# A change to a kernel

A Trainium2 kernel in raw Bass. Each change is traced through the code before it is run; then its result is given, and at the end why.

## The inputs

From the reference program:

~~~python
kernel_name = 'mk_adaln_d1_jaxref_r8_2581e8'
~~~

The reference program's inputs, by name, type and shape:

~~~text
L0_attn_x: float32 [16, 512, 128]
L0_attn_Wq: float32 [128, 128]
L0_attn_bq: float32 [128]
L0_attn_Wk: float32 [128, 128]
L0_attn_bk: float32 [128]
L0_attn_Wv: float32 [128, 128]
L0_attn_bv: float32 [128]
L0_attn_Wo: float32 [128, 128]
L0_attn_bo: float32 [128]
L0_attn_ln_g: float32 [128]
L0_attn_ln_b: float32 [128]
L0_ffn_router_w: float32 [128, 8]
L0_ffn_w_in: float32 [8, 128, 128]
L0_ffn_b_in: float32 [8, 128]
L0_ffn_w_out: float32 [8, 128, 128]
L0_ffn_b_out: float32 [8, 128]
L0_c: float32 [16, 128]
L0_wmod: float32 [128, 768]
~~~

## The kernel

This version passes the check below. Parts that the changes do not touch are left out, as marked.

~~~python
from contextlib import ExitStack
import concourse.bass as bass
from concourse import mybir
F32 = mybir.dt.float32
F32R = mybir.dt.float32r
ALU = mybir.AluOpType
ACT = mybir.ActivationFunctionType
AX = mybir.AxisListType
P = 128
LN_EPS = 1e-5
# ... lines 11 to 22 stand in the diff
    with ExitStack() as ctx:
        def sb(name, shape, dt=F32):
            return ctx.enter_context(nc.sbuf_tensor(name, shape, dt))
        def sem(name):
            return ctx.enter_context(nc.semaphore(name))
# ... lines 28 to 38 left out
        NROW = NE + 3
        rows = sb("rows", [NROW, P])
        cols = sb("cols", [P, NROW])
# ... lines 42 to 50 left out
        win_hi = sb("win_hi", [P, NE, P], F32R)
        win_lo = sb("win_lo", [P, NE, P], F32R)
        wout = sb("wout", [P, NE, P])
# ... lines 54 to 61 stand in the diff
        wmod_sb = sb("wmod_sb", [P, NMOD, P])
        modT = sb("modT", [P, NB, 5])
        gsign_b = sb("gsign_b", [P, NB])
        gabs_b = sb("gabs_b", [P, NB])
        gsign_a = sb("gsign_a", [NB, P])
        gabs_a = sb("gabs_a", [NB, P])
        ga_rows = sb("ga_rows", [NB, 2, P])
        lnb_bc = sb("lnb_bc", [P, NB])
        attn_const = sb("attn_const", [NB, P])
        gates = sb("gates", [P, NB, 2, P])
        x_all = sb("x_all", [P, NB, T, P])
# ... lines 73 to 94 left out
        qT = sb("qT", [P, NTOK])
        v_sb = sb("v_sb", [P, T, P])
# ... lines 97 to 100 left out
        s3 = sb("s3", [P, P])
        outT = sb("outT", [P, NTOK])
        sq = sb("sq", [P, NTOK])
        wog = sb("wog", [P, P])
        ve_o = sb("ve_o", [P, T])
        rstd_o = sb("rstd_o", [P, T])
        st2 = sb("st2", [P, T, 6])
        mv2 = sb("mv2", [P, T, 2])
# ... lines 109 to 115 stand in the diff
        lg = sb("lg", [P, T, NE])
        top = sb("top", [P, T, 8])
        top2 = sb("top2", [P, T, 8])
        lg_cut = sb("lg_cut", [P, T, NE])
        lshift = sb("lshift", [P, T, NE])
        elg = sb("elg", [P, T, NE])
        esum = sb("esum", [P, T])
# ... lines 123 to 170 stand in the diff
        block = ctx.enter_context(nc.Block())
# ... lines 172 to 197 stand in the diff
            pool.memset(top2[:, :, :], 3.0e38).then_inc(s["const_set"], 1)
            pool.wait_ge(s["const_set"], 1)
            pool.affine_select(out=ident[:, :], in_=ident[:, :], compare_op=ALU.not_equal, fill=1.0, base=0,
                               pattern=[[-1, P]], channel_multiplier=1).then_inc(s["const_ready"], 1)
            pool.wait_ge(s["const_set"], 2)
# ... lines 203 to 223 stand in the diff
                pool.tensor_tensor(wog[:, :], wo_gain[:, :], gates[:, n, 0, :], ALU.mult).then_inc(s["wog_ready"], 1)
            def q_norm(n):
                pool.wait_ge(s["qinv_ready"], n + 1)
                pool.tensor_tensor(qn[:, :, :], eq[:, :, :], qinv[:, :].unsqueeze(2).to_broadcast([P, T * HEADS, HEAD_DIM]),
                                   ALU.mult).then_inc(s["qn_ready"], 1)
            def rstd_O(n):
                pool.wait_ge(s["veo_done"], n + 1)
                pool.tensor_tensor(rstd_o[:, :], ve_o[:, :], neg_half[:, :], ALU.pow).then_inc(s["rstdo_ready"], 1)
            def rstd_B(n):
# ... lines 233 to 257 stand in the diff
            la, lb = s["loads_a"], s["loads_b"]
            act.dma_start(c_sb[:, :], c).then_inc(la, DMA)
            act.dma_start(wmod_sb[:, :, :], wmod.rearrange("k (j c) -> k j c", j=NMOD)).then_inc(la, DMA)
            for j, wt in enumerate((Wq, Wv, Wk, Wo)):
                act.dma_start(w_nat[:, j, :], wt).then_inc(la, DMA)
            act.dma_start(rows[0:NE, :], b_in).then_inc(la, DMA)
            for j, r in enumerate((bk, ln_g, ln_b)):
                act.dma_start(rows[NE + j:NE + j + 1, :], r.rearrange("(a n) -> a n", a=1)).then_inc(la, DMA)
            act.dma_start(bo_bc[:, :], bo.rearrange("(a n) -> a n", a=1).to_broadcast([NB, P])).then_inc(la, DMA)
            act.dma_start(bv_mask[:, :], bv.rearrange("(a n) -> a n", a=1).to_broadcast([P, P])).then_inc(la, DMA)
# ... lines 268 to 282 left out
            def h_evac(n):
                act.wait_ge(s["hT_done"], n + 1)
                act.wait_ge(s["modA_ready"], n + 1)
                act.activation(h[:, :], pA[:, :], ACT.Identity, bias=modA[:, 1:2], scale=modA[:, 0:1]).then_inc(s["h_ready"], 1)
                act.activation(h_hi[:, :], pA[:, :], ACT.Identity, bias=modA[:, 1:2], scale=modA[:, 0:1]).then_inc(s["hhi_ready"], 1)
            def h2_evac(n, par):
                act.wait_ge(s["h2T_done"], n + 1)
                act.wait_ge(s["modB_ready"], n + 1)
                act.activation(h2[:, :], pB[:, :], ACT.Identity, bias=modB[:, par, 1:2], scale=modB[:, par, 0:1]).then_inc(s["h2_ready"], 1)
                act.activation(h2_hi[:, par, :], pB[:, :], ACT.Identity, bias=modB[:, par, 1:2], scale=modB[:, par, 0:1]).then_inc(s["h2hi_ready"], 1)
            def exp_k(n):
                act.wait_ge(s["kshift_ready"], n + 1)
                act.activation(ekT[:, :], pA[:, :], ACT.Exp, bias=kshift[:, 0:1], accum_out=ksum[:, :]).then_inc(s["ek_exp"], 1)
            def exp_q(n):
                act.wait_ge(s["qs_ready"], n + 1)
                act.activation(eq[:, :, :], qs[:, :, :], ACT.Exp).then_inc(s["eq_ready"], 1)
# ... lines 299 to 301 left out
            def ek_evac(n):
                act.wait_ge(s["ekT_done"], n + 1)
                act.activation(ek[:, :, :].rearrange("p t c -> p (t c)"), pA[:, :], ACT.Copy).then_inc(s["ek_ready"], 1)
# ... lines 305 to 359 stand in the diff
            mm = pe.matmul
            pe.wait_ge(s["const_ready"], 1)
            pe.wait_ge(s["loads_a"], DMA * LOADS_A)
            for j in range(4):
                pe.transpose(pQT[:, j * P:(j + 1) * P], w_nat[:, j, :], ident[:, :]).then_inc(s["tr_w"], 1)
            pe.transpose(pA[:, 0:NROW], rows[:, :], ident[0:NROW, 0:NROW]).then_inc(s["tr_small"], 1)
            pe.wait_ge(s["silu_ready"], 1)
            pe.transpose(pH[:, 0, 0:NB], silu_c[:, :], ident[0:NB, 0:NB]).then_inc(s["tr_small"], 1)
            pe.wait_ge(s["cols_ready"], 3)
            for i, j in enumerate((1, 0, 4, 3, 5)):
                mm(pB[:, i * NB:(i + 1) * NB], wmod_sb[:, j, :], silu_cT[:, :], start=True, stop=True)
# ... lines 371 to 380 stand in the diff
            def kT(n):
                pe.wait_ge(s["hlo_ready"], n + 1)
                mm(pA[:, :], wk_hi[:, :], h_hi[:, :], start=True, stop=False)
# ... lines 384 to 390 stand in the diff
                    o = pQV[:, t, :, :].rearrange("p a c -> p (a c)")
                    ts = slice(t * P, (t + 1) * P)
                    mm(o, h_hi[:, ts], hi, start=True, stop=False)
                    mm(o, h_hi[:, ts], lo, start=False, stop=False)
                    mm(pQV[:, t, 0, :], bq_ones[:, :], bq_pad[:, :], start=False, stop=False)
                    i = mm(o, h_lo[:, ts], hi, start=False, stop=True)
                i.then_inc(s["qv_done"], 1)
            def ek_back(n):
                pe.wait_ge(s["ek_exp"], n + 1)
                for t in range(T):
                    i = pe.transpose(pA[:, t * P:(t + 1) * P], ekT[:, t * P:(t + 1) * P], ident[:, :])
                i.then_inc(s["ekT_done"], 1)
            def q_turn(n):
                pe.wait_ge(s["v_ready"], n + 1)
                pe.wait_ge(s["qn_ready"], n + 1)
                qf = qn[:, :, :].rearrange("p a d -> p (a d)")
                for t in range(T):
                    i = pe.transpose(pQT[:, t * P:(t + 1) * P], qf[:, t * P:(t + 1) * P], ident[:, :])
                i.then_inc(s["qT_done"], 1)
# ... lines 410 to 424 stand in the diff
            def project(n):
# ... lines 426 to 436 stand in the diff
                i.then_inc(s["h2T_done"], 1)
            def logits(n):
                pe.wait_ge(s["h2hi_ready"], n + 1)
                for t in range(T):
                    i = mm(pB[:, t * NE:(t + 1) * NE], h2[:, t * P:(t + 1) * P], rw[:, :], start=True, stop=True)
# ... lines 442 to 447 stand in the diff
            def hidden(b, par, e):
                if e == 0:
                    pe.wait_ge(s["h2lo_ready"], b + 1)
                w(pe, "gelu_done", NE * b + e - 1)
                o = pH[:, e % 2, :]
# ... lines 453 to 534 stand in the diff
            dve.memset(bq_pad[:, :].bitcast(F32), 0.0)
            dve.memset(bq_ones32[:, :], 0.0)
            dve.memset(bout_hi[:, :].bitcast(F32), 0.0)
            dve.memset(bout_lo[:, :].bitcast(F32), 0.0).then_inc(s["prep_v"], 1)
            dve.wait_ge(s["prep_v"], 1)
            dve.memset(bq_ones32[0:1, :], 1.0)
            dve.memset(bq_ones32[32:33, :], 1.0).then_inc(s["prep_v"], 1)
            dve.wait_ge(s["prep_v"], 2)
            dve.tensor_copy(bq_ones[:, :], bq_ones32[:, :]).then_inc(s["prep_w"], 1)
# ... lines 544 to 552 left out
            dve.tensor_tensor(wk_lo[:, :], pQT[:, 2 * P:3 * P], wk_hi[:, :].bitcast(F32), ALU.subtract).then_inc(s["prep_w"], 1)
            dve.tensor_scalar(wo_gain[:, :], woT[:, :], cols[:, NE + 1:NE + 2], None, ALU.mult).then_inc(s["prep_c"], 1)
# ... lines 555 to 557 left out
                dve.tensor_scalar(modT[:, :, i], pmod[:, i, :], plus, None, ALU.add).then_inc(s["prep_mod"], 1)
            def hold_gate(sign, mag, src, dst, done):
                dve.tensor_scalar(sign, src, 0.0, 2.0, ALU.is_ge, ALU.mult)
                dve.tensor_copy(mag, src).then_inc(s["prep_v"], 1)
                hold_gate.count += 1
                dve.wait_ge(s["prep_v"], hold_gate.count)
                dve.scalar_tensor_tensor(out=mag, in0=mag, scalar=-1.0, in1=src, op0=ALU.mult, op1=ALU.max).then_inc(s["prep_v"], 1)
                hold_gate.count += 1
                dve.wait_ge(s["prep_v"], hold_gate.count)
                dve.tensor_scalar(mag, mag, GATE_MIN, None, ALU.max).then_inc(s["prep_v"], 1)
                hold_gate.count += 1
                dve.wait_ge(s["prep_v"], hold_gate.count)
                dve.scalar_tensor_tensor(out=dst, in0=sign, scalar=-1.0, in1=mag, op0=ALU.add, op1=ALU.mult).then_inc(s[done], 1)
            hold_gate.count = 2
            hold_gate(gsign_b[:, :], gabs_b[:, :], pmod[:, 4, :], modT[:, :, 4], "prep_mod")
            hold_gate(gsign_a[:, :], gabs_a[:, :], pY[0:NB, 0:P], ga_rows[:, 0, :], "rows_ready")
# ... lines 574 to 583 stand in the diff
            dve.tensor_copy(bout_hi[0:2 * NE, :], bout_ld[:, :]).then_inc(s["prep_v"], 1)
            dve.wait_ge(s["prep_v"], hold_gate.count + 1)
            dve.tensor_tensor(bq_pad[32:33, :], bq_ld[32:33, :], bq_tmp[32:33, :].bitcast(F32), ALU.subtract).then_inc(s["prep_w"], 1)
            dve.tensor_tensor(bout_lo[0:2 * NE, :], bout_ld[:, :], bout_hi[0:2 * NE, :].bitcast(F32), ALU.subtract).then_inc(s["prep_w"], 1)
            dve.wait_ge(s["w_hi_ready"], 4)
            dve.tensor_tensor(win_lo[:, :, :], win[:, :, :], win_hi[:, :, :].bitcast(F32), ALU.subtract).then_inc(s["prep_w"], 1)
            dve.wait_ge(s["prep_b"], 1)
            def x_here(n):
                dve.wait_ge(s["x_loaded"], DMA * (n + 1))
            def ln1_stats(n):
                for t in range(T):
                    dve.bn_stats(st1[:, t, :], x_all[:, n, t, :]).then_inc(s["st1_done"], 1)
            def ln1_stats_here(n):
                dve.wait_ge(s["st1_done"], T * n + T)
            def ln1_var(n):
                for t in range(T):
                    dve.bn_aggr(mv1[:, t, :], st1[:, t, :]).then_inc(s["mv1_done"], 1)
                dve.wait_ge(s["mv1_done"], T * n + T)
                dve.tensor_scalar(ve1[:, :], mv1[:, :, 1], LN_EPS, None, ALU.add).then_inc(s["ve1_done"], 1)
            def ln1_apply(n):
                dve.wait_ge(s["rstd1_ready"], n + 1)
                w(dve, "hT_done", n)
                for t in range(T):
                    dve.tensor_scalar(xn1[:, t, :], x_all[:, n, t, :], mv1[:, t, 0:1], rstd1[:, t:t + 1],
                                      ALU.subtract, ALU.mult).then_inc(s["xn1_ready"], 1)
            def h_low(n):
                dve.wait_ge(s["hhi_ready"], n + 1)
                dve.tensor_tensor(h_lo[:, :], h[:, :], h_hi[:, :].bitcast(F32), ALU.subtract).then_inc(s["hlo_ready"], 1)
            def k_max(n):
                dve.wait_ge(s["kT_done"], n + 1)
                dve.tensor_reduce(kmax[:, :], pA[:, :], AX.X, ALU.max).then_inc(s["kmax_done"], 1)
                dve.wait_ge(s["kmax_done"], n + 1)
                dve.tensor_tensor(kbmax[:, :], kmax[:, :], cols[:, NE:NE + 1], ALU.add).then_inc(s["kbmax_done"], 1)
                dve.wait_ge(s["kbmax_done"], n + 1)
                dve.tensor_tensor(kshift[:, :], cols[:, NE:NE + 1], kbmax[:, :], ALU.subtract).then_inc(s["kshift_ready"], 1)
# ... lines 619 to 625 stand in the diff
                                  ALU.subtract).then_inc(s["qs_ready"], 1)
            def q_sum(n):
                dve.wait_ge(s["eq_ready"], n + 1)
                dve.tensor_reduce(qsum[:, :], eq[:, :, :], AX.X, ALU.add).then_inc(s["qsum_done"], 1)
                dve.wait_ge(s["qsum_done"], n + 1)
                dve.reciprocal(qinv[:, :], qsum[:, :]).then_inc(s["qinv_ready"], 1)
            def k_inv(n):
                dve.wait_ge(s["ek_exp"], n + 1)
                dve.reciprocal(kinv[:, :], ksum[:, :]).then_inc(s["kinv_ready"], 1)
            def state_out(n):
# ... lines 636 to 643 left out
                dve.tensor_scalar(smean[:, :], srow[:, :], -1.0 / C, None, ALU.mult).then_inc(s["smean_done"], 1)
                dve.wait_ge(s["smean_done"], n + 1)
                dve.tensor_scalar(s3[:, :], s2[:, :], smean[:, 0:1], None, ALU.add).then_inc(s["s_ready"], 1)
            def out_var(n):
                dve.wait_ge(s["ssq_done"], n + 1)
                dve.tensor_scalar(ve_o[:, :], pSSQ, 1.0 / C, LN_EPS, ALU.mult, ALU.add).then_inc(s["veo_done"], 1)
            def residual1(n):
                dve.wait_ge(s["wo_done"], n + 1)
# ... lines 652 to 658 stand in the diff
            def ln2_stats(n):
                for t in range(T):
                    dve.bn_stats(st2[:, t, :], x_all[:, n, t, :]).then_inc(s["st2_done"], 1)
            def ln2_stats_here(n):
                dve.wait_ge(s["st2_done"], T * n + T)
# ... lines 664 to 668 left out
            def ln2_apply(n):
                dve.wait_ge(s["rstd2_ready"], n + 1)
                w(dve, "h2T_done", n)
                for t in range(T):
                    dve.tensor_scalar(xn2[:, t, :], x_all[:, n, t, :], mv2[:, t, 0:1], rstd2[:, t:t + 1],
                                      ALU.subtract, ALU.mult).then_inc(s["xn2_ready"], 1)
# ... lines 675 to 679 left out
                dve.tensor_copy(lg[:, :, :].rearrange("p t e -> p (t e)"), pB[:, 0:T * NE]).then_inc(s["lg_ready"], 1)
# ... lines 681 to 690 left out
            def gates_out(n):
                dve.wait_ge(s["cut_done"], T * n + T)
                dve.tensor_tensor(chosen[:, :, :], lg[:, :, :], lg_cut[:, :, :], ALU.not_equal).then_inc(s["chosen_done"], 1)
                dve.wait_ge(s["elg_ready"], n + 1)
                dve.tensor_reduce(esum[:, :], elg[:, :, :], AX.X, ALU.add).then_inc(s["esum_done"], 1)
                dve.wait_ge(s["chosen_done"], n + 1)
                dve.tensor_tensor(echosen[:, :, :], elg[:, :, :], chosen[:, :, :], ALU.mult).then_inc(s["echosen_done"], 1)
# ... lines 698 to 779 stand in the diff
        "L0_ffn_b_out", "L0_c", "L0_wmod"]
def kernel(**inputs):
# ... lines 782 to 785 left out
    arrays, args = {}, []
    for name in _INS:
        a = np.ascontiguousarray(inputs[name])
        arrays[f"in_{name}"] = a
        args.append(nc.dram_tensor(f"in_{name}", a.shape, mybir.dt.from_np(a.dtype), kind="ExternalInput").ap())
# ... lines 791 to 796 stand in the diff
~~~

## The check

Each version is built for the chip and then run in the instruction-level simulator with its race detector on. The run must end, and the outputs must be finite and agree with the reference within bounds. A version can fail by a data race, a semaphore race, a deadlock, NaN or inf, wrong values, a read of memory that it has not written, or a refusal by the build. The simulator fills memory that was never written with NaN and refuses most reads of bytes that still belong to an earlier tile. The race detector takes semaphore waits and drains, with what follows from them, as order. Queue order serves between TensorE's matmuls and transposes, except in the row-tile case below; on another engine it does not order a compute instruction's write after an earlier compute instruction's read, whatever the distance. It also counts as data races, when nothing orders them, two engines on one PSUM bank and 32-partition quadrant, reads included; two matmuls from different row tiles of one tiling mode into one bank and quadrant; and two Pool instructions in which different Q7 cores both read or both write the same 16 partitions, the cores being counted from each operand's start partition. A wait on an engine's compute instruction covers its earlier compute instructions. Most reads of SBUF or PSUM bytes last written under another tensor's name are refused, padding included.

## Change 1, to the kernel above

~~~diff
--- before.py
+++ after.py
@@ -11,12 +11,15 @@
 GATE_MIN = 0.25
 HEAD_DIM = 8
 DMA = 16
-def adaln_block(nc, x, Wq, bq, Wk, bk, Wv, bv, Wo, bo, ln_g, ln_b, router_w, w_in, b_in, w_out, b_out, c, wmod, out, gate_scratch):
+def adaln_block(nc, x, Wq, bq, Wk, bk, Wv, bv, Wo, bo, ln_g, ln_b, router_w, w_in, b_in, w_out, b_out, c, wmod, out, gate_scratch, route_scratch):
     NB, NTOK, C = x.shape
     T = NTOK // P
     NE = router_w.shape[1]
     HEADS = C // HEAD_DIM
     NMOD = wmod.shape[1] // C
+    ROW = 32
+    U = 4
+    PARTS = 4
     assert C == P and NTOK == 512 and NE == 8 and w_in.shape[2] == P and NMOD == 6
     x_v = x.rearrange("b (p t) c -> b p (t c)", t=T)
     out_v = out.rearrange("b (p t) c -> b p (t c)", t=T)
@@ -54,8 +57,6 @@
         bout_ld = sb("bout_ld", [2 * NE, P])
         bout_hi = sb("bout_hi", [P, P], F32R)
         bout_lo = sb("bout_lo", [P, P], F32R)
-        sel32 = sb("sel32", [P, NE, P])
-        sel = sb("sel", [P, NE, P], F32R)
         c_sb = sb("c_sb", [NB, P])
         silu_c = sb("silu_c", [NB, P])
         silu_cT = sb("silu_cT", [P, NB])
@@ -109,7 +110,8 @@
         ve2 = sb("ve2", [P, T])
         rstd2 = sb("rstd2", [P, T])
         xn2 = sb("xn2", [P, T, P])
-        modB = sb("modB", [P, 2, 3])
+        modB = sb("modB", [P, 2, 2])
+        modG = sb("modG", [P, 2, 1])
         h2 = sb("h2", [P, NTOK])
         h2_hi = sb("h2_hi", [P, 2, NTOK], F32R)
         h2_lo = sb("h2_lo", [P, 2, NTOK], F32R)
@@ -123,48 +125,49 @@
         einv = sb("einv", [P, T])
         chosen = sb("chosen", [P, T, NE])
         echosen = sb("echosen", [P, T, NE])
-        gate = sb("gate", [P, T, NE])
         gate_hi = sb("gate_hi", [P, T, NE], F32R)
         gate2 = sb("gate2", [P, T, P])
         gateT = sb("gateT", [P, 2, NTOK], F32R)
-        u = sb("u", [P, 2, NTOK])
-        v = sb("v", [P, 2, NTOK])
+        gate_rows = sb("gate_rows", [ROW + NE, NTOK])
+        gate_bc = sb("gate_bc", [P, 2, NE, NTOK])
+        u = sb("u", [P, U, NTOK])
+        v = sb("v", [P, U, NTOK])
         yg = sb("yg", [P, NTOK])
         pH = ctx.enter_context(nc.psum_tensor("pH", [P, 2, NTOK], F32))
-        pG = ctx.enter_context(nc.psum_tensor("pG", [P, NTOK], F32))
+        pC = ctx.enter_context(nc.psum_tensor("pC", [P, NTOK], F32))
         pY = ctx.enter_context(nc.psum_tensor("pY", [P, NTOK], F32))
         pB = ctx.enter_context(nc.psum_tensor("pB", [P, NTOK], F32))
         pQV = ctx.enter_context(nc.psum_tensor("pQV", [P, T, 2, P], F32))
         pA = ctx.enter_context(nc.psum_tensor("pA", [P, NTOK], F32))
         pQV_flat = pQV[:, :, :, :].rearrange("p t w c -> p (t w c)")
         pQT = pQV_flat[:, 0:NTOK]
-        pS = pQV_flat[:, NTOK:NTOK + P]
-        pSSQ = pQV_flat[:, NTOK + P:NTOK + P + T]
+        pS = pC[:, 0:P]
+        pSSQ = pB[:, T * NE:T * NE + T]
         q_view = pQV[:, :, 0, :].rearrange("p t (h d) -> p t h d", d=HEAD_DIM)
         s = {n: sem(n) for n in (
             "x_loaded loads_a loads_b const_set const_ready silu_ready tr_w tr_small cols_ready w_hi_ready prep_w mm_mod prep_mod "
-            "mm_const rows_ready gates_stored gates_loaded prep_v prep_b prep_c sel_ready "
+            "mm_const rows_ready gates_stored gates_loaded prep_v prep_b prep_c  "
             "st1_done mv1_done ve1_done rstd1_ready xn1_ready "
             "hT_done modA_ready h_ready hhi_ready hlo_ready kT_done kmax_done kbmax_done kshift_ready ek_exp kinv_ready qv_done qmax_done qs_ready v_ready "
             "eq_ready qsum_done qinv_ready qn_ready ekT_done ek_ready qT_done qT_ready state_done s1_done s2_done smean_done s_ready out_done "
             "outT_ready sq_ready ssq_done veo_done rstdo_ready xg_ready wog_ready wo_done x1_ready st2_done mv2_done ve2_done rstd2_ready xn2_ready "
             "modB_ready h2T_done h2_ready h2hi_ready h2lo_ready logits_done lg_ready top_done top2_done cut_done lshift_ready elg_ready "
             "esum_done einv_done chosen_done echosen_done gate_done ghi_done gate2_ready gateT_done gateT_ready "
-            "mm1_done gelu_done pg_done v_done mm2_done yg_ready yT_done out_ready stored"
+            "gf_ready row_stored part0 part1 part2 part3 modG_ready mm1_done gelu_done v_done mm2_done yg_ready yT_done out_ready stored"
         ).split()}
         def w(eng, name, value):
             if not (isinstance(value, int) and value <= 0):
                 eng.wait_ge(s[name], value)
         LOADS_A = 12
         LOADS_B = 7
-        N_FULL = NB - 3
+        N_FULL = NB - 4
         def run(eng, step):
-            for b in (-3, -2, -1, 0):
+            for b in (-4, -3, -2, -1, 0):
                 step(b, b % 2)
-            with eng.Fori(1, N_FULL - 1, 2) as i:
+            with eng.Fori(1, N_FULL - 2, 2) as i:
                 step(i, 1)
                 step(i + 1, 0)
-            for b in range(N_FULL, NB + 1):
+            for b in range(N_FULL - 1, NB + 1):
                 step(b, b % 2)
         def has(b, stage):
             return not isinstance(b, int) or 0 <= b + stage < NB
@@ -172,26 +175,37 @@
         @block.sync
         def _(sp):
             sp.dma_start(x_all[:, 0, :, :], x_v[0]).then_inc(s["x_loaded"], DMA)
-            for n in (1, 2):
-                sp.wait_ge(s["x_loaded"], DMA * n)
-                sp.dma_start(x_all[:, n, :, :], x_v[n]).then_inc(s["x_loaded"], DMA)
-            sp.wait_ge(s["rows_ready"], 3)
-            sp.dma_start(gate_scratch, ga_rows[:, :, :].rearrange("b w c -> b (w c)")).then_inc(s["gates_stored"], DMA)
-            sp.wait_ge(s["gates_stored"], DMA)
-            sp.dma_start(gates[:, :, :, :].rearrange("p b w c -> p (b w c)"),
-                         gate_scratch.rearrange("(a b) n -> a (b n)", a=1).to_broadcast([P, NB * 2 * P])).then_inc(s["gates_loaded"], DMA)
-            with sp.Fori(3, NB) as i:
-                sp.wait_ge(s["x_loaded"], DMA * i)
-                sp.dma_start(x_all[:, i, :, :], x_v[i]).then_inc(s["x_loaded"], DMA)
-            with sp.Fori(0, NB) as i:
-                sp.wait_ge(s["out_ready"], i + 1)
-                sp.dma_start(out_v[i], x_all[:, i, :, :]).then_inc(s["stored"], DMA)
+            def spread_mod_gates():
+                sp.wait_ge(s["rows_ready"], 3)
+                sp.dma_start(gate_scratch, ga_rows[:, :, :].rearrange("b w c -> b (w c)")).then_inc(s["gates_stored"], DMA)
+                sp.wait_ge(s["gates_stored"], DMA)
+                sp.dma_start(gates[:, :, :, :].rearrange("p b w c -> p (b w c)"),
+                             gate_scratch.rearrange("(a b) n -> a (b n)", a=1).to_broadcast([P, NB * 2 * P])).then_inc(s["gates_loaded"], DMA)
+            def step(b, par):
+                nxt = (par + 1) % 2
+                if has(b, 5):
+                    sp.wait_ge(s["x_loaded"], DMA * (b + 5))
+                    sp.dma_start(x_all[:, b + 5, :, :], x_v[b + 5]).then_inc(s["x_loaded"], DMA)
+                if isinstance(b, int) and b == -3:
+                    spread_mod_gates()
+                if has(b, -1):
+                    sp.wait_ge(s["out_ready"], b)
+                    sp.dma_start(out_v[b - 1], x_all[:, b - 1, :, :]).then_inc(s["stored"], DMA)
+                if has(b, 1):
+                    sp.wait_ge(s["gf_ready"], b + 2)
+                    sp.dma_start(route_scratch[nxt], gate_rows[ROW:ROW + NE, :]).then_inc(s["row_stored"], DMA)
+                    sp.wait_ge(s["row_stored"], DMA * (b + 2))
+                    for j in range(PARTS):
+                        es = slice(j * NE // PARTS, (j + 1) * NE // PARTS)
+                        sp.dma_start(gate_bc[:, nxt, es, :].rearrange("p e n -> p (e n)"),
+                                     route_scratch[nxt, es, :].rearrange("(a e) n -> a (e n)", a=1).to_broadcast([P, NE // PARTS * NTOK])
+                                     ).then_inc(s[f"part{j}"], DMA)
+            run(sp, step)
             sp.wait_ge(s["stored"], DMA * NB)
         @block.gpsimd
         def _(pool):
             pool.memset(ident[:, :], 0.0).then_inc(s["const_set"], 1)
             pool.memset(blockmask[:, :], 1.0).then_inc(s["const_set"], 1)
-            pool.memset(sel32[:, :, :], 0.0).then_inc(s["const_set"], 1)
             pool.memset(neg_half[:, :], -0.5)
             pool.memset(ones_col[:, :], 1.0)
             pool.memset(gate2[:, :, :], 0.0)
@@ -203,21 +217,20 @@
             bm = blockmask[:, :].rearrange("p (h d) -> p h d", d=HEAD_DIM)
             pool.affine_select(out=bm, in_=bm, compare_op=ALU.is_ge, fill=0.0, base=0,
                                pattern=[[-HEAD_DIM, HEADS], [0, HEAD_DIM]], channel_multiplier=1).then_inc(s["const_set"], 1)
-            pool.wait_ge(s["const_set"], 5)
+            pool.wait_ge(s["const_set"], 4)
             pool.affine_select(out=bm, in_=bm, compare_op=ALU.is_ge, fill=0.0, base=HEAD_DIM - 1,
                                pattern=[[HEAD_DIM, HEADS], [0, HEAD_DIM]], channel_multiplier=-1).then_inc(s["const_ready"], 1)
-            pool.affine_select(out=sel32[:, :, :], in_=sel32[:, :, :], compare_op=ALU.not_equal, fill=1.0, base=0,
-                               pattern=[[-1, NE], [0, P]], channel_multiplier=1).then_inc(s["const_set"], 1)
-            pool.wait_ge(s["const_set"], 6)
-            pool.affine_select(out=sel32[:, :, :], in_=sel32[:, :, :], compare_op=ALU.not_equal, fill=1.0, base=-NE,
-                               pattern=[[-1, NE], [0, P]], channel_multiplier=1).then_inc(s["const_ready"], 1)
             def rstd_L(n):
                 pool.wait_ge(s["ve1_done"], n + 1)
                 pool.tensor_tensor(rstd1[:, :], ve1[:, :], neg_half[:, :], ALU.pow).then_inc(s["rstd1_ready"], 1)
             def mod_A(n):
                 pool.tensor_copy(modA[:, :], modT[:, n, 0:2]).then_inc(s["modA_ready"], 1)
             def mod_B(n, par):
-                pool.tensor_copy(modB[:, par, :], modT[:, n, 2:5]).then_inc(s["modB_ready"], 1)
+                w(pool, "h2hi_ready", n - 1)
+                pool.tensor_copy(modB[:, par, :], modT[:, n, 2:4]).then_inc(s["modB_ready"], 1)
+            def mod_G(b, par):
+                w(pool, "yg_ready", b - 1)
+                pool.tensor_copy(modG[:, par, :], modT[:, b, 4:5]).then_inc(s["modG_ready"], 1)
             def gated_const(n):
                 pool.tensor_tensor(x_all[:, n, :, :], x_all[:, n, :, :],
                                    gates[:, n, 1, :].unsqueeze(1).to_broadcast([P, T, P]), ALU.add).then_inc(s["xg_ready"], 1)
@@ -233,25 +246,29 @@
                 pool.wait_ge(s["ve2_done"], n + 1)
                 pool.tensor_tensor(rstd2[:, :], ve2[:, :], neg_half[:, :], ALU.pow).then_inc(s["rstd2_ready"], 1)
             def step(b, par):
+                if isinstance(b, int) and b == -3:
+                    pool.wait_ge(s["prep_mod"], 5)
                 if isinstance(b, int) and b == -2:
-                    pool.wait_ge(s["prep_mod"], 5)
                     pool.wait_ge(s["gates_loaded"], DMA)
                     pool.wait_ge(s["prep_c"], 1)
-                if has(b, 1) and has(b, 1):
-                    w(pool, "out_ready", b)
+                if has(b, 1):
                     mod_B(b + 1, (par + 1) % 2)
+                if has(b, 0):
+                    mod_G(b, par)
+                if has(b, 3):
+                    w(pool, "hhi_ready", b + 3)
+                    mod_A(b + 3)
                 if has(b, 2):
-                    w(pool, "hhi_ready", b + 2)
-                    mod_A(b + 2)
                     pool.wait_ge(s["xn1_ready"], T * (b + 3))
                     w(pool, "wo_done", b + 2)
                     gated_const(b + 2)
-                    q_norm(b + 2)
+                    rstd_O(b + 2)
                 if has(b, 3):
-                    rstd_L(b + 3)
+                    q_norm(b + 3)
                 if has(b, 2):
-                    rstd_O(b + 2)
                     rstd_B(b + 2)
+                if has(b, 4):
+                    rstd_L(b + 4)
             run(pool, step)
         @block.scalar
         def _(act):
@@ -305,55 +322,62 @@
             def qT_evac(n):
                 act.wait_ge(s["qT_done"], n + 1)
                 act.activation(qT[:, :], pQT, ACT.Copy).then_inc(s["qT_ready"], 1)
+            def v_evac(n):
+                act.wait_ge(s["qs_ready"], n + 1)
+                act.activation(v_sb[:, :, :], pQV[:, :, 1, :], ACT.Copy).then_inc(s["v_ready"], 1)
             def outT_evac(n):
                 act.wait_ge(s["out_done"], n + 1)
-                act.activation(sq[:, :], pA[:, :], ACT.Square).then_inc(s["sq_ready"], 1)
-                act.activation(outT[:, :], pA[:, :], ACT.Copy).then_inc(s["outT_ready"], 1)
+                act.activation(sq[:, :], pC[:, :], ACT.Square).then_inc(s["sq_ready"], 1)
+                act.activation(outT[:, :], pC[:, :], ACT.Copy).then_inc(s["outT_ready"], 1)
             def gateT_evac(n, par):
                 act.wait_ge(s["gateT_done"], n + 1)
+                w(act, "row_stored", DMA * n)
+                act.activation(gate_rows[ROW:ROW + NE, :], pB[ROW:ROW + NE, :], ACT.Copy).then_inc(s["gf_ready"], 1)
                 act.activation(gateT[:, par, :], pB[:, :], ACT.Copy).then_inc(s["gateT_ready"], 1)
             def gelu(b, e):
                 act.wait_ge(s["mm1_done"], NE * b + e + 1)
-                w(act, "v_done", NE * b + e - 1)
-                act.activation(u[:, e % 2, :], pH[:, e % 2, :], ACT.Gelu_apprx_tanh, bias=cols[:, e:e + 1]).then_inc(s["gelu_done"], 1)
+                w(act, "v_done", NE * b + e - U + 1)
+                act.activation(u[:, e % U, :], pH[:, e % 2, :], ACT.Gelu_apprx_tanh, bias=cols[:, e:e + 1]).then_inc(s["gelu_done"], 1)
             def y_gate(b, par):
                 act.wait_ge(s["mm2_done"], NE * (b + 1))
-                act.activation(yg[:, :], pY[:, :], ACT.Copy, scale=modB[:, par, 2:3]).then_inc(s["yg_ready"], 1)
+                act.wait_ge(s["modG_ready"], b + 1)
+                act.activation(yg[:, :], pY[:, :], ACT.Copy, scale=modG[:, par, 0:1]).then_inc(s["yg_ready"], 1)
             def step(b, par):
-                M, B, A = has(b, 0), has(b, 1), has(b, 2)
+                M, B, A2, A1 = has(b, 0), has(b, 1), has(b, 2), has(b, 3)
+                nxt = (par + 1) % 2
+                if M:
+                    gelu(b, 0)
+                if A1:
+                    h_evac(b + 3)
+                if B:
+                    h2_evac(b + 1, nxt)
+                if M:
+                    gelu(b, 1)
                 if has(b, -1):
-                    y_gate(b - 1, (par + 1) % 2)
-                if M:
-                    gelu(b, 0)
-                if A:
-                    h_evac(b + 2)
-                if M:
-                    gelu(b, 1)
-                if B:
-                    h2_evac(b + 1, (par + 1) % 2)
+                    y_gate(b - 1, nxt)
                 if M:
                     gelu(b, 2)
                     gelu(b, 3)
-                if A:
-                    exp_k(b + 2)
-                    exp_q(b + 2)
+                if A2:
+                    outT_evac(b + 2)
                 if B:
                     exp_router(b + 1)
-                if A:
-                    ek_evac(b + 2)
+                if A1:
+                    exp_k(b + 3)
+                    exp_q(b + 3)
+                    v_evac(b + 3)
                 if M:
                     gelu(b, 4)
-                if A:
-                    qT_evac(b + 2)
-                if M:
                     gelu(b, 5)
-                if B:
-                    gateT_evac(b + 1, (par + 1) % 2)
-                if A:
-                    outT_evac(b + 2)
+                if A1:
+                    ek_evac(b + 3)
                 if M:
                     gelu(b, 6)
                     gelu(b, 7)
+                if A1:
+                    qT_evac(b + 3)
+                if B:
+                    gateT_evac(b + 1, nxt)
             run(act, step)
         @block.tensor
         def _(pe):
@@ -371,10 +395,10 @@
             mm(pY[0:NB, 0:P], silu_cT[:, :], wmod_sb[:, 2, :], start=True, stop=True)
             pe.wait_ge(s["w_hi_ready"], 3)
             mm(pY[0:NB, P:2 * P], lnb_bc[:, :], woT[:, :], start=True, stop=True).then_inc(s["mm_mod"], 1)
-            pe.wait_ge(s["prep_w"], 8)
+            pe.wait_ge(s["prep_w"], 7)
             def hT(n):
                 pe.wait_ge(s["xn1_ready"], T * (n + 1))
-                w(pe, "outT_ready", n)
+                w(pe, "ek_ready", n)
                 for t in range(T):
                     i = pe.transpose(pA[:, t * P:(t + 1) * P], xn1[:, t, :], ident[:, :])
                 i.then_inc(s["hT_done"], 1)
@@ -384,7 +408,7 @@
                 mm(pA[:, :], wk_lo[:, :], h_hi[:, :], start=False, stop=False)
                 mm(pA[:, :], wk_hi[:, :], h_lo[:, :], start=False, stop=True).then_inc(s["kT_done"], 1)
             def qv(n):
-                w(pe, "x1_ready", T * n)
+                w(pe, "qT_ready", n)
                 hi = wqv_hi[:, :, :].rearrange("p a c -> p (a c)")
                 lo = wqv_lo[:, :, :].rearrange("p a c -> p (a c)")
                 for t in range(T):
@@ -410,15 +434,18 @@
             def state(n):
                 pe.wait_ge(s["v_ready"], n + 1)
                 pe.wait_ge(s["ek_ready"], n + 1)
+                w(pe, "x1_ready", T * n)
                 for t in range(T):
                     i = mm(pS, ek[:, t, :], v_sb[:, t, :], start=(t == 0), stop=(t == T - 1))
                 i.then_inc(s["state_done"], 1)
             def attend(n):
                 pe.wait_ge(s["s_ready"], n + 1)
                 pe.wait_ge(s["qT_ready"], n + 1)
-                mm(pA[:, :], s3[:, :], qT[:, :], start=True, stop=True).then_inc(s["out_done"], 1)
+                mm(pC[:, :], s3[:, :], qT[:, :], start=True, stop=True).then_inc(s["out_done"], 1)
             def ssq(n):
                 pe.wait_ge(s["sq_ready"], n + 1)
+                w(pe, "lg_ready", n)
+                w(pe, "top_done", T * n)
                 for t in range(T):
                     i = mm(pSSQ[:, t:t + 1], sq[:, t * P:(t + 1) * P], ones_col[:, :], start=True, stop=True)
                 i.then_inc(s["ssq_done"], 1)
@@ -426,11 +453,10 @@
                 pe.wait_ge(s["outT_ready"], n + 1)
                 pe.wait_ge(s["wog_ready"], n + 1)
                 for t in range(T):
-                    i = mm(pQT[:, t * P:(t + 1) * P], outT[:, t * P:(t + 1) * P], wog[:, :], start=True, stop=True)
+                    i = mm(pC[:, t * P:(t + 1) * P], outT[:, t * P:(t + 1) * P], wog[:, :], start=True, stop=True)
                 i.then_inc(s["wo_done"], 1)
             def h2T(n):
                 pe.wait_ge(s["xn2_ready"], T * (n + 1))
-                w(pe, "out_ready", n - 1)
                 w(pe, "gateT_ready", n)
                 for t in range(T):
                     i = pe.transpose(pB[:, t * P:(t + 1) * P], xn2[:, t, :], ident[:, :])
@@ -442,6 +468,8 @@
                 i.then_inc(s["logits_done"], 1)
             def gate_turn(n):
                 pe.wait_ge(s["gate2_ready"], n + 1)
+                w(pe, "out_ready", n - 1)
+                w(pe, "veo_done", n + 2 if not isinstance(n, int) else min(n + 2, NB))
                 for t in range(T):
                     i = pe.transpose(pB[:, t * P:(t + 1) * P], gate2[:, t, :], ident[:, :])
                 i.then_inc(s["gateT_done"], 1)
@@ -453,82 +481,78 @@
                 mm(o, win_hi[:, e, :], h2_hi[:, par, :], start=True, stop=False)
                 mm(o, win_lo[:, e, :], h2_hi[:, par, :], start=False, stop=False)
                 mm(o, win_hi[:, e, :], h2_lo[:, par, :], start=False, stop=True).then_inc(s["mm1_done"], 1)
-            def spread_gate(b, par, e):
+            def combine(b, par, e):
                 if e == 0:
                     pe.wait_ge(s["gateT_ready"], b + 1)
-                w(pe, "v_done", NE * b + e)
-                mm(pG[:, :], sel[:, e, :], gateT[:, par, :], start=True, stop=True).then_inc(s["pg_done"], 1)
-            def combine(b, par, e):
-                if e == 0:
                     w(pe, "yg_ready", b)
                     mm(pY[:, :], bout_hi[:, :], gateT[:, par, :], start=True, stop=False)
                     mm(pY[:, :], bout_lo[:, :], gateT[:, par, :], start=False, stop=False)
                 pe.wait_ge(s["v_done"], NE * b + e + 1)
-                mm(pY[:, :], wout[:, e, :], v[:, e % 2, :], start=False, stop=(e == NE - 1)).then_inc(s["mm2_done"], 1)
+                mm(pY[:, :], wout[:, e, :], v[:, e % U, :], start=False, stop=(e == NE - 1)).then_inc(s["mm2_done"], 1)
             def y_turn(b):
+                clip = (lambda n: n) if not isinstance(b, int) else (lambda n: min(n, NB))
                 pe.wait_ge(s["yg_ready"], b + 1)
-                w(pe, "gateT_ready", b + 2 if not isinstance(b, int) else min(b + 2, NB))
+                w(pe, "lg_ready", clip(b + 3))
+                w(pe, "top_done", T * clip(b + 3))
+                w(pe, "veo_done", clip(b + 4))
                 for t in range(T):
                     i = pe.transpose(pB[:, t * P:(t + 1) * P], yg[:, t * P:(t + 1) * P], ident[:, :])
                 i.then_inc(s["yT_done"], 1)
             def step(b, par):
-                M, B, A = has(b, 0), has(b, 1), has(b, 2)
+                Y, M, B, A2, A1 = has(b, -1), has(b, 0), has(b, 1), has(b, 2), has(b, 3)
                 nxt = (par + 1) % 2
                 if M:
                     hidden(b, par, 0)
-                    spread_gate(b, par, 0)
-                if A:
-                    hT(b + 2)
-                if has(b, -1):
-                    y_turn(b - 1)
-                if M:
-                    hidden(b, par, 1)
-                    combine(b, par, 0)
-                    spread_gate(b, par, 1)
-                if A:
-                    kT(b + 2)
+                if A1:
+                    hT(b + 3)
                 if B:
                     h2T(b + 1)
+                if Y:
+                    combine(b - 1, nxt, 6)
+                if M:
+                    hidden(b, par, 1)
+                if A2:
+                    state(b + 2)
+                if Y:
+                    combine(b - 1, nxt, 7)
                 if M:
                     hidden(b, par, 2)
-                    combine(b, par, 1)
-                    spread_gate(b, par, 2)
-                if A:
-                    qv(b + 2)
                 if B:
                     logits(b + 1)
-                if M:
+                if A1:
+                    kT(b + 3)
+                if M:
+                    combine(b, par, 0)
                     hidden(b, par, 3)
+                if A1:
+                    qv(b + 3)
+                if A2:
+                    attend(b + 2)
+                if M:
+                    combine(b, par, 1)
+                    hidden(b, par, 4)
+                if A2:
+                    ssq(b + 2)
+                    project(b + 2)
+                if M:
                     combine(b, par, 2)
-                    spread_gate(b, par, 3)
-                    hidden(b, par, 4)
+                    hidden(b, par, 5)
+                if Y:
+                    y_turn(b - 1)
+                if M:
                     combine(b, par, 3)
-                    spread_gate(b, par, 4)
-                if A:
-                    ek_back(b + 2)
-                    state(b + 2)
-                if M:
-                    hidden(b, par, 5)
+                    hidden(b, par, 6)
+                if A1:
+                    ek_back(b + 3)
+                if M:
                     combine(b, par, 4)
-                    spread_gate(b, par, 5)
-                if A:
-                    q_turn(b + 2)
+                    hidden(b, par, 7)
+                if A1:
+                    q_turn(b + 3)
                 if B:
                     gate_turn(b + 1)
-                if A:
-                    attend(b + 2)
-                if M:
-                    hidden(b, par, 6)
+                if M:
                     combine(b, par, 5)
-                    spread_gate(b, par, 6)
-                if A:
-                    ssq(b + 2)
-                    project(b + 2)
-                if M:
-                    hidden(b, par, 7)
-                    combine(b, par, 6)
-                    spread_gate(b, par, 7)
-                    combine(b, par, 7)
             run(pe, step)
         @block.vector
         def _(dve):
@@ -574,10 +598,9 @@
             dve.tensor_tensor(attn_const[:, :], pY[0:NB, P:2 * P], bo_bc[:, :], ALU.add).then_inc(s["rows_ready"], 1)
             dve.wait_ge(s["rows_ready"], 2)
             dve.tensor_tensor(ga_rows[:, 1, :], ga_rows[:, 0, :], attn_const[:, :], ALU.mult).then_inc(s["rows_ready"], 1)
-            dve.wait_ge(s["const_ready"], 3)
+            dve.wait_ge(s["const_ready"], 2)
             dve.wait_ge(s["loads_a"], DMA * LOADS_A)
             dve.tensor_tensor(bv_mask[:, :], bv_mask[:, :], blockmask[:, :], ALU.mult).then_inc(s["prep_b"], 1)
-            dve.tensor_copy(sel[:, :, :], sel32[:, :, :]).then_inc(s["prep_w"], 1)
             dve.wait_ge(s["loads_b"], DMA * LOADS_B)
             dve.tensor_copy(bq_pad[0:1, :], bq_ld[0:1, :]).then_inc(s["prep_w"], 1)
             dve.tensor_copy(bq_tmp[32:33, :], bq_ld[32:33, :])
@@ -619,7 +642,6 @@
             def q_shift(n):
                 dve.wait_ge(s["qv_done"], n + 1)
                 dve.tensor_reduce(qmax[:, :].rearrange("p (t h) -> p t h", t=T), q_view, AX.X, ALU.max).then_inc(s["qmax_done"], 1)
-                dve.tensor_copy(v_sb[:, :, :], pQV[:, :, 1, :]).then_inc(s["v_ready"], 1)
                 dve.wait_ge(s["qmax_done"], n + 1)
                 dve.tensor_tensor(qs[:, :, :].rearrange("p (t h) d -> p t h d", t=T), q_view,
                                   qmax[:, :].rearrange("p (t h) -> p t h", t=T).unsqueeze(3).to_broadcast([P, T, HEADS, HEAD_DIM]),
@@ -652,7 +674,7 @@
                 dve.wait_ge(s["rstdo_ready"], n + 1)
                 dve.wait_ge(s["xg_ready"], n + 1)
                 for t in range(T):
-                    dve.scalar_tensor_tensor(out=x_all[:, n, t, :], in0=pQT[:, t * P:(t + 1) * P], scalar=rstd_o[:, t:t + 1],
+                    dve.scalar_tensor_tensor(out=x_all[:, n, t, :], in0=pC[:, t * P:(t + 1) * P], scalar=rstd_o[:, t:t + 1],
                                              in1=x_all[:, n, t, :], op0=ALU.mult, op1=ALU.add).then_inc(s["x1_ready"], 1)
             def x1_here(n):
                 dve.wait_ge(s["x1_ready"], T * n + T)
@@ -698,82 +720,86 @@
                 dve.wait_ge(s["esum_done"], n + 1)
                 dve.reciprocal(einv[:, :], esum[:, :]).then_inc(s["einv_done"], 1)
                 dve.wait_ge(s["einv_done"], n + 1)
-                dve.tensor_tensor(gate[:, :, :], echosen[:, :, :], einv[:, :].unsqueeze(2).to_broadcast([P, T, NE]),
+                w(dve, "gateT_done", n)
+                gate = gate2[:, :, ROW:ROW + NE]
+                dve.tensor_tensor(gate, echosen[:, :, :], einv[:, :].unsqueeze(2).to_broadcast([P, T, NE]),
                                   ALU.mult).then_inc(s["gate_done"], 1)
                 dve.wait_ge(s["gate_done"], n + 1)
-                dve.tensor_copy(gate_hi[:, :, :], gate[:, :, :]).then_inc(s["ghi_done"], 1)
+                dve.tensor_copy(gate_hi[:, :, :], gate).then_inc(s["ghi_done"], 1)
                 dve.wait_ge(s["ghi_done"], n + 1)
-                w(dve, "gateT_done", n)
                 dve.tensor_copy(gate2[:, :, 0:NE], gate_hi[:, :, :].bitcast(F32))
-                dve.tensor_tensor(gate2[:, :, NE:2 * NE], gate[:, :, :], gate_hi[:, :, :].bitcast(F32),
+                dve.tensor_tensor(gate2[:, :, NE:2 * NE], gate, gate_hi[:, :, :].bitcast(F32),
                                   ALU.subtract).then_inc(s["gate2_ready"], 1)
-            def weigh(b, e):
+            def weigh(b, par, e):
                 dve.wait_ge(s["gelu_done"], NE * b + e + 1)
-                dve.wait_ge(s["pg_done"], NE * b + e + 1)
-                w(dve, "mm2_done", NE * b + e - 1)
-                dve.tensor_tensor(v[:, e % 2, :], u[:, e % 2, :], pG[:, :], ALU.mult).then_inc(s["v_done"], 1)
+                dve.wait_ge(s[f"part{e * PARTS // NE}"], DMA * (b + 1))
+                w(dve, "mm2_done", NE * b + e - U + 1)
+                dve.tensor_tensor(v[:, e % U, :], u[:, e % U, :], gate_bc[:, par, e, :], ALU.mult).then_inc(s["v_done"], 1)
             def residual2(b):
                 dve.wait_ge(s["yT_done"], b + 1)
                 xb = x_all[:, b, :, :]
                 dve.tensor_tensor(xb, pB[:, :].rearrange("p (t c) -> p t c", t=T), xb, ALU.add).then_inc(s["out_ready"], 1)
             def step(b, par):
-                M, B, A, L = has(b, 0), has(b, 1), has(b, 2), has(b, 3)
+                Y, M, B, A2, A1, L = has(b, -1), has(b, 0), has(b, 1), has(b, 2), has(b, 3), has(b, 4)
                 nxt = (par + 1) % 2
-                if M:
-                    weigh(b, 0)
-                if B:
-                    ln2_apply(b + 1)
-                if has(b, -1):
-                    residual2(b - 1)
-                if A:
-                    h_low(b + 2)
-                if M:
-                    weigh(b, 1)
+                if Y:
+                    weigh(b - 1, nxt, 7)
+                if A1:
+                    h_low(b + 3)
+                if M:
+                    weigh(b, par, 0)
+                if A2:
+                    state_out(b + 2)
                 if B:
                     h2_low(b + 1, nxt)
-                if A:
-                    k_max(b + 2)
-                if L:
-                    x_here(b + 3)
-                if M:
-                    weigh(b, 2)
-                if A:
-                    q_shift(b + 2)
+                if M:
+                    weigh(b, par, 1)
+                if A1:
+                    k_max(b + 3)
                 if B:
                     route(b + 1)
-                if L:
-                    ln1_stats(b + 3)
-                    ln1_stats_here(b + 3)
-                if M:
-                    weigh(b, 3)
-                if L:
-                    ln1_var(b + 3)
-                if A:
-                    k_inv(b + 2)
-                    q_sum(b + 2)
-                if M:
-                    weigh(b, 4)
+                if M:
+                    weigh(b, par, 2)
+                if A1:
+                    q_shift(b + 3)
+                if A2:
+                    out_var(b + 2)
+                if M:
+                    weigh(b, par, 3)
+                if A2:
+                    residual1(b + 2)
+                    x1_here(b + 2)
+                if A1:
+                    k_inv(b + 3)
+                if A2:
+                    ln2_stats(b + 2)
                 if B:
                     gates_out(b + 1)
-                if A:
-                    state_out(b + 2)
+                if A1:
+                    q_sum(b + 3)
+                if M:
+                    weigh(b, par, 4)
+                if A2:
+                    ln2_stats_here(b + 2)
                 if L:
-                    ln1_apply(b + 3)
-                if M:
-                    weigh(b, 5)
-                if A:
-                    out_var(b + 2)
-                    residual1(b + 2)
-                    x1_here(b + 2)
-                if M:
-                    weigh(b, 6)
-                if A:
-                    ln2_stats(b + 2)
-                    ln2_stats_here(b + 2)
-                if M:
-                    weigh(b, 7)
-                if A:
+                    x_here(b + 4)
+                if Y:
+                    residual2(b - 1)
+                if A2:
                     ln2_var(b + 2)
+                if L:
+                    ln1_stats(b + 4)
+                    ln1_stats_here(b + 4)
+                if M:
+                    weigh(b, par, 5)
+                if L:
+                    ln1_var(b + 4)
+                if A2:
+                    ln2_apply(b + 2)
+                if M:
+                    weigh(b, par, 6)
+                if L:
+                    ln1_apply(b + 4)
             run(dve, step)
 _INS = ["L0_attn_x", "L0_attn_Wq", "L0_attn_bq", "L0_attn_Wk", "L0_attn_bk", "L0_attn_Wv", "L0_attn_bv", "L0_attn_Wo",
         "L0_attn_bo", "L0_attn_ln_g", "L0_attn_ln_b", "L0_ffn_router_w", "L0_ffn_w_in", "L0_ffn_b_in", "L0_ffn_w_out",
@@ -791,6 +817,7 @@
     x_shape = arrays["in_L0_attn_x"].shape
     out = nc.dram_tensor("out", x_shape, F32, kind="ExternalOutput").ap()
     gate_scratch = nc.dram_tensor("gate_scratch", (x_shape[0], 2 * P), F32, kind="Internal").ap()
-    adaln_block(nc, *args, out, gate_scratch)
+    route_scratch = nc.dram_tensor("route_scratch", (2, arrays["in_L0_ffn_router_w"].shape[1], 4 * P), F32, kind="Internal").ap()
+    adaln_block(nc, *args, out, gate_scratch, route_scratch)
     r = run_bass_kernel_spmd(nc, [arrays], core_ids=[0])
     return r.results[0]["out"]
~~~

### Trace

1. The diff, hunk by hunk.
- Header: adds `route_scratch`, `ROW=32`, `U=4`, `PARTS=4`.
- Buffers: removes `sel32`, `sel`, `gate`. Splits `modB` into `modB` and `modG`. Adds `gate_rows` and `gate_bc`. Gives `u` and `v` four slots.
- PSUM: `pG` becomes `pC`. `pS` moves to `pC`, `pSSQ` to `pB` columns 32..35.
- Semaphores: adds `gf_ready`, `row_stored`, `part0..3`, `modG_ready`; drops `sel_ready`, `pg_done`. `run` starts at -4.
- SP: per-step x loads, out stores, gate row store and four broadcast loads.
- Pool: constants recounted, `mod_G` added, stages shifted.
- ACT: `v_evac` added, `gateT_evac` also fills `gate_rows`, `y_gate` uses `modG`.
- PE: new waits and banks, no `spread_gate`, `combine` 6 and 7 moved into the next step.
- DVE: `weigh` multiplies by `gate_bc`, stages shifted.
- Host: allocates `route_scratch` (2, 8, 512).

2. Do the constant counts hold? `const_set` gets ident 1, blockmask 2, top2 3, first blockmask select 4. The Pool wait for 4 matches. `const_ready` reaches 2, which DVE awaits. `prep_w` loses one increment (the `sel` copy) and the wait drops from 8 to 7. These close.

3. Loop bounds, with NB=8 as a trial: N_FULL=4, `Fori(1, 2, 2)` runs b=1,2, then the range is 3..8. The largest symbolic b+5 is 7. With NB=16 the loop covers 1..10 and b+5 reaches 15. An even NB works, as the old bounds also needed.

4. Bank `pB`. In step b: `h2T(b+1)`, `logits(b+1)`, `ssq(b+2)`, `y_turn(b-1)`, `gate_turn(b+1)`. `logits` waits `h2hi_ready`. `ssq` waits `lg_ready` b+2 and `top_done`. `y_turn` waits `veo_done` b+3. `gate_turn` waits `out_ready` b and `veo_done` b+3. The next `h2T` waits `gateT_ready`. At b=NB-1 there is no `h2T`; `combine(b, par, 0)` has waited `gateT_ready` NB before `y_turn`. At b=NB, `v_done` for expert 7 comes from DVE after `residual2(NB-2)`. The bank closes. The omitted routing lines are unseen.

5. Bank `pC`. `state(n)` waits `x1_ready` T*n, so `residual1(n-1)` has read. `attend` waits `s_ready`. `project` waits `outT_ready`, which follows `sq` on ACT. `residual1` waits `wo_done`. Closed.

6. `pQV` and `pA`. `v_evac` waits `qs_ready`, so DVE and ACT do not meet in the bank. `q_turn` waits `v_ready` and `qn_ready`. `qv(n)` waits `qT_ready` n. `hT(n)` waits `ek_ready` n; `kT` waits `hlo_ready`; `ek_back` waits `ek_exp`. Closed.

7. Single buffers now spanning stages. `ek`, `v_sb`, `qT` for n+1 are written after `ekT_done`, `qs_ready`, `qT_done` of n+1. All of these come from PE work behind the buffer's reader: `state(n)` for `ek` and `v_sb`, `attend(n)` for `qT`. `kinv`: `k_inv(n+1)` follows `residual1(n)`, whose `wo_done` chains back through `s_ready`. `mv1`: `h_low(n)` waits `hhi_ready`, which implies `xn1_ready`, before `ln1_var(n+1)`. `modG` waits `yg_ready` b-1, two slots. Closed.

8. Slots of four. `gelu(b,e)` waits `v_done` 8b+e-3, so the multiply that read slot e%4 is done. `weigh(b,e)` waits `mm2_done` 8b+e-3. For e=3 that is 8b, met by `combine(b-1,7)`, itself fed by `weigh(b-1,7)`, first in DVE's step. No cycle.

9. Deadlock through Pool: `gated_const(b+2)`, `rstd_O(b+2)`, `q_norm(b+3)`, `rstd_B(b+2)`, `rstd_L(b+4)`. DVE runs `out_var`, `residual1`, `q_sum`, `ln2_var`, `ln1_var` in that same order. ACT runs `outT_evac` and `exp_router` before `exp_k`. PE reaches `attend` before needing expert 4. SP stores out b-1 before waiting `gf_ready` b+2, and `residual2(b-1)` precedes that. At b=-3 the SP gates load needs only the DVE preamble. No cycle.

10. Gate values. `gate2` columns 32..39 hold the full gate and the rest outside 0..15 is zero. `gateT` rows 32..39 meet zero rows of `bout_hi` and `bout_lo` by the memsets. `gate_rows[32:40]` is written by ACT under that name before SP reads it on `gf_ready`. ACT rewrites it after `row_stored` DMA*n. Closed.

11. `route_scratch` and `gate_bc` reuse. Block n writes parity n%2, last read for block n-2. PE's `combine(n-2,7)` waited on `weigh(n-2,7)`, which waited on `part3`. `gate_turn(n)` is later on PE, then `gf_ready`. The data order holds at distance two.

12. `part0..3` share one semaphore each across successive blocks. Can block n+1's load be in flight while block n's is not known to have landed? SP issues part loads for n+1 in step n after `gf_ready` n+2. That needs `gateT_evac(n+1)`, hence `gate_turn(n+1)`. PE order before it is `combine(b, par, 4)`, `hidden(b, par, 7)`, `q_turn`, `gate_turn(b + 1)`, and only then `combine(b, par, 5)`. `combine` 4 waits `v_done` 8n+5, so `weigh(n,4)` is done. It waited `part2` (4*4//8=2). Parts 0, 1, 2 are therefore proven landed.

13. Part 3 is first awaited by `weigh(n,6)` (6*4//8=3). Does anything else order it before the next issue? `gelu(n,7)` on ACT waits `v_done` 8n+4, only expert 3. `gate_turn` waits `gate2_ready`, from `gates_out(n+1)` before `weigh` 4. It also waits `out_ready` n, from `residual2(n-1)` before `weigh` 5, and `veo_done`, earlier still. SP's own waits are `x_loaded`, `out_ready` n, `gf_ready`, and `row_stored` DMA*(n+2). None covers `weigh(n,6)`, and SP never waits on a part semaphore.

14. With n=0: `part3` for block 0 is issued in step -1 with target 16. In step 0 SP may issue block 1's `part3` while `dve.wait_ge(s["part3"], 16)` is still open and block 0's load is unfinished as far as any wait shows. The Trainium skill's DMA page says completion is not FIFO per issuing engine, and that two DMAs in flight on one semaphore let a wait for 16·(k+1) pass on the later one's early increments. So queue order on SP does not close this. By contrast `x_loaded` is waited on by SP before each further load. The final `stored` wait asks for the total. The different `gate_bc` parity avoids a write overlap but not the mixed count. The pattern repeats for every n up to NB-2.

15. SBUF growth is about 35 KiB (`gate_bc` 32768, `u` and `v` 8192, `gate_rows` 2048, less about 8.3 KiB). The total cannot be formed, as several buffers are unseen.

16. Weighing: banks, slots, counts and progress close. The one open place is `part3`. Its wait for block n can be met by increments of two loads that nothing orders, which is visible by block 1's load. The absence of an ordering edge holds on every schedule, though whether it bites in the data depends on timing. The forecast is a semaphore race on `part3`.

Verdict before the run: it fails with a semaphore race (chance of passing: 24 in 100).

### Result

The version failed with a semaphore race.

~~~text
SemaphoreRace: SP (I-80) increments semaphore 194:part3 from 16 to 32 and is not ordered after DVE (I-2603)'s wait for it >= 16, which can be met by SP (I-71) (incremented it to 16) and also by this update: on hardware the wait may pass after either.
~~~

## Trying a fix

Steps 13 and 14 found this: SP's I-71 takes part3 to 16, I-80 takes it to 32, and nothing places I-80 after DVE I-2603's wait or after I-71's landing. SP must await each part's previous load before reissuing it, independently of DVE.

~~~diff
--- before.py
+++ after.py
@@ -197,4 +197,5 @@
                     sp.wait_ge(s["row_stored"], DMA * (b + 2))
                     for j in range(PARTS):
+                        w(sp, f"part{j}", DMA * (b + 1))
                         es = slice(j * NE // PARTS, (j + 1) * NE // PARTS)
                         sp.dma_start(gate_bc[:, nxt, es, :].rearrange("p e n -> p (e n)"),
~~~

Before block b+1's load, b+1 loads of that part have been issued, so the awaited count is 16*(b+1); at b=-1 `w` skips it. Each increment then follows those counted by DVE's wait. The new wait depends only on loads already issued by SP, so it adds no cycle and no space. The chief risk is a second fault hidden by the first, perhaps through left-out lines; the printed reuse orders appear closed. Chance of passing: 85 in 100.

The patched version passed the check.

The run confirms that awaiting a part's earlier load orders the next increment; the patched version was not run on a chip. It cures the fault. "SP must await each part's previous load" is too strong: parts 0 to 2 were already ordered, and waiting on `v_done` for `NE * b + 7` before `part3` would also serve, though untried. Given up is overlap of two blocks' loads of part 3, the only part whose loads could overlap before.

## Why change 1 failed

The deciding rule is in the message and in the Trainium skill's DMA page: loads in flight on one semaphore may fill each other's count. An increment that a wait does not count is safe once it follows either the wait or the increments that the wait counted.

Before the change no DMA carried these gates. `spread_gate` wrote `pG` by a matmul that counted `pg_done`, after waiting for `v_done` of the previous expert.

On a chip the wait could pass with part of block n's gates unlanded, if the two loads overlap; not run.

The trace in hindsight. Steps 12 to 14 decided it, and they hold.
Step 15 is false in its sizes: "about 35 KiB" and "less about 8.3 KiB". Removed are 4096 + 4096 + 128 = 8320 bytes, 8.1 KiB; the net is 43008 - 8320 = 34688 bytes, 33.9 KiB.
The patched version keeps these buffers, so it settles the doubt about space. It also agrees, in the simulator, with the closures of banks, slots and progress.
Steps 4, 5, 7, 9 and 15 rested partly on left-out lines, in 5 and 7 those of `state_out`.

To carry over. When a change issues loads for successive blocks on one semaphore, check that the next load is ordered after the consumer's wait for the previous one, or after that load's own completion, separately for each part. A double-buffered destination does not give that order.
